# Handover from attention to the feed-forward part: earlier transpose of the down-projection scales, and the first gate/up steps done per 128-row tile

A Trainium2 kernel in raw Bass, reviewed for correctness before it was run.

## The reference

~~~python
import numpy as np
import jax
import jax.numpy as jnp
def _softmax(x, axis=-1):
    return jax.nn.softmax(x, axis=axis)
def _gelu(x):
    return jax.nn.gelu(x, approximate=True)
def _silu(x):
    return jax.nn.silu(x)
def _sigmoid(x):
    return jax.nn.sigmoid(x)
def _layernorm(x, axis=-1, eps=1e-05):
    m = jnp.mean(x, axis=axis, keepdims=True)
    v = jnp.var(x, axis=axis, keepdims=True)
    return (x - m) / jnp.sqrt(v + eps)
def _scatter_add(tgt, idx, src, axis=0):
    return tgt.at[idx].add(src)
def _segment_sum(src, seg, n):
    return jax.ops.segment_sum(src, seg, n)
kernel_name = 'mk_flamingo_gated_d1_seqx_r2_8cf811'
def setup_inputs(seed: int=0):
    np.random.seed(seed)
    _w = jnp.asarray
    def _rec_inputs():
        import jax
        import jax.numpy as jnp
        _rk = jax.random.key(seed)
        x = -0.0005207 + 1.001 * jax.random.normal(jax.random.fold_in(_rk, 1), (2, 2048, 512), jnp.float32)
        _lenS = 2048 - jax.random.randint(jax.random.fold_in(_rk, 7), (2,), 0, max(1, 2048 // 4) + 1, jnp.int32)
        _lenS2 = 77 - jax.random.randint(jax.random.fold_in(_rk, 8), (2,), 0, max(1, 77 // 4) + 1, jnp.int32)
        _ctx_1024P = jax.random.normal(jax.random.fold_in(_rk, 12), (2, 16, 512), jnp.float32)
        _ctx_1024c = jax.random.dirichlet(jax.random.fold_in(_rk, 512), 0.3 * jnp.ones((16,), jnp.float32), (2, 77))
        _ctx_1024t = jnp.einsum('bsk,bkd->bsd', _ctx_1024c, _ctx_1024P)
        _ctx_1024t = _ctx_1024t * jax.lax.rsqrt(jnp.mean(jnp.square(_ctx_1024t)) + 1e-12) * 0.953939
        ctx_1024 = 0.00191187 + 0.999416 * (_ctx_1024t + 0.3 * jax.random.normal(jax.random.fold_in(_rk, 612), (2, 77, 512), jnp.float32))
        _validS = jnp.arange(2048)[None, :] < _lenS[:, None]
        _validS2 = jnp.arange(77)[None, :] < _lenS2[:, None]
        _causal = jnp.tril(jnp.ones((2048, 2048), dtype=bool))
        mask_BxS_ff1 = jnp.where(jnp.ones((2, 2048), dtype=bool), 1.0, 0.0).astype(jnp.float32)
        mask_BxS2_ik0 = jnp.where(jnp.broadcast_to(_validS2[:, :], (2, 77)), 0, 1).astype(jnp.int32)
        _g = jax.random.normal(jax.random.fold_in(_rk, 9001), (2, 1), jnp.float32)
        _g = jnp.sign(_g) * jnp.maximum(jnp.abs(_g), 1.0) + (_g == 0) * 1.0
        g_xattn = _g[0]
        g_ffn = _g[1]
        return (x, ctx_1024, mask_BxS_ff1, mask_BxS2_ik0, g_xattn, g_ffn)
    x, ctx_1024, mask_BxS_ff1, mask_BxS2_ik0, g_xattn, g_ffn = _rec_inputs()
    def _L0_xattn_setup():
        import jax, jax.numpy as jnp
        import numpy as np
        B, F, T, D = (8, 128, 32, 512)
        NEG = -1e+30
        key = jax.random.key(seed)
        ks = jax.random.split(key, 10)
        s = 1.0 / np.sqrt(D)
        return {'features': jax.random.normal(ks[0], (B, F, D), jnp.float32), 'masks': jnp.ones((B, F), jnp.float32), 'textual_features': jax.random.normal(ks[1], (B, T, D), jnp.float32), 'q_masks': jax.random.randint(ks[2], (B, T), 0, 2, jnp.int32), 'Ws': jax.random.normal(ks[3], (D, D), jnp.float32) * s, 'W': jax.random.normal(ks[4], (D, D), jnp.float32) * s, 'w': jax.random.normal(ks[5], (D, 1), jnp.float32) * s, 'b': jax.random.normal(ks[6], (1, D), jnp.float32) * s, 'Wcw': jax.random.normal(ks[7], (1, D), jnp.float32) * s, 'bcw': jnp.zeros((1,), jnp.float32), 'Wcb': jax.random.normal(ks[8], (1, D), jnp.float32) * s, 'bcb': jnp.zeros((1,), jnp.float32)}
    _L0_xattn_all = _L0_xattn_setup()
    _L0_xattn_in = {k: v for k, v in _L0_xattn_all.items() if k in ('Ws', 'W', 'w', 'b', 'Wcw', 'bcw', 'Wcb', 'bcb')}
    del _L0_xattn_all
    def _L0_ffn_setup():
        import jax, jax.numpy as jnp
        import numpy as np
        QMAX = 127.0
        def _ste_round(v):
            return v + jax.lax.stop_gradient(jnp.round(v) - v)
        def _act_fake_quant(x, clip_factor):
            scale = jax.nn.sigmoid(clip_factor) * jnp.max(jnp.abs(x)) / QMAX
            return jnp.clip(_ste_round(x / scale), -QMAX - 1.0, QMAX) * scale
        def _weight_fake_quant(w):
            scale = jnp.max(jnp.abs(w), axis=1, keepdims=True) / QMAX
            return jnp.clip(_ste_round(w / scale), -QMAX - 1.0, QMAX) * scale
        key = jax.random.key(seed)
        k1, k2, k3, k4 = jax.random.split(key, 4)
        B, S, H, I = (8, 4096, 512, 1408)
        return {'x': jax.random.normal(k1, (B, S, H), dtype=jnp.float32), 'clip_x': jnp.full((1,), 4.0, dtype=jnp.float32), 'clip_down': jnp.full((1,), 4.0, dtype=jnp.float32), 'w_gate': jax.random.normal(k2, (I, H), dtype=jnp.float32) * 0.02, 'w_up': jax.random.normal(k3, (I, H), dtype=jnp.float32) * 0.02, 'w_down': jax.random.normal(k4, (H, I), dtype=jnp.float32) * 0.02}
    _L0_ffn_all = _L0_ffn_setup()
    _L0_ffn_in = {k: v for k, v in _L0_ffn_all.items() if k in ('clip_x', 'clip_down', 'w_gate', 'w_up', 'w_down')}
    del _L0_ffn_all
    return {'x': x, 'ctx_1024': ctx_1024, 'mask_BxS_ff1': mask_BxS_ff1, 'mask_BxS2_ik0': mask_BxS2_ik0, 'g_xattn': g_xattn, 'g_ffn': g_ffn, 'L0_xattn_Ws': _L0_xattn_in['Ws'], 'L0_xattn_W': _L0_xattn_in['W'], 'L0_xattn_w': _L0_xattn_in['w'], 'L0_xattn_b': _L0_xattn_in['b'], 'L0_xattn_Wcw': _L0_xattn_in['Wcw'], 'L0_xattn_bcw': _L0_xattn_in['bcw'], 'L0_xattn_Wcb': _L0_xattn_in['Wcb'], 'L0_xattn_bcb': _L0_xattn_in['bcb'], 'L0_ffn_clip_x': _L0_ffn_in['clip_x'], 'L0_ffn_clip_down': _L0_ffn_in['clip_down'], 'L0_ffn_w_gate': _L0_ffn_in['w_gate'], 'L0_ffn_w_up': _L0_ffn_in['w_up'], 'L0_ffn_w_down': _L0_ffn_in['w_down']}
def reference(x, ctx_1024, mask_BxS_ff1, mask_BxS2_ik0, g_xattn, g_ffn, L0_xattn_Ws, L0_xattn_W, L0_xattn_w, L0_xattn_b, L0_xattn_Wcw, L0_xattn_bcw, L0_xattn_Wcb, L0_xattn_bcb, L0_ffn_clip_x, L0_ffn_clip_down, L0_ffn_w_gate, L0_ffn_w_up, L0_ffn_w_down):
    import jax
    import jax.numpy as jnp
    def _L0_xattn_ref(features, masks, textual_features, q_masks, Ws, W, w, b, Wcw, bcw, Wcb, bcb):
        import jax, jax.numpy as jnp
        import numpy as np
        B, F, T, D = (8, 128, 32, 512)
        NEG = -1e+30
        txt_proj = jnp.einsum('btd,de->bte', textual_features, Ws)
        feat_proj = jnp.einsum('bfd,de->bfe', features, W)
        h = jnp.tanh(txt_proj[:, None, :, :] + feat_proj[:, :, None, :] + b[None, None, :, :][..., 0, :])
        rho = jnp.einsum('bftd,d->bft', h, w[:, 0])
        qm = q_masks.astype(jnp.float32)
        rho = rho + (1.0 - qm)[:, None, :] * NEG
        att = jax.nn.softmax(rho, axis=-1)
        txt_h = jnp.einsum('bft,btd->bfd', att, textual_features)
        w_s = jnp.tanh(jnp.einsum('bfd,od->bfo', txt_h, Wcw) + bcw)
        b_s = jnp.tanh(jnp.einsum('bfd,od->bfo', txt_h, Wcb) + bcb)
        return w_s * features + b_s
    def _L0_ffn_ref(x, clip_x, clip_down, w_gate, w_up, w_down):
        import jax, jax.numpy as jnp
        import numpy as np
        QMAX = 127.0
        def _ste_round(v):
            return v + jax.lax.stop_gradient(jnp.round(v) - v)
        def _act_fake_quant(x, clip_factor):
            scale = jax.nn.sigmoid(clip_factor) * jnp.max(jnp.abs(x)) / QMAX
            return jnp.clip(_ste_round(x / scale), -QMAX - 1.0, QMAX) * scale
        def _weight_fake_quant(w):
            scale = jnp.max(jnp.abs(w), axis=1, keepdims=True) / QMAX
            return jnp.clip(_ste_round(w / scale), -QMAX - 1.0, QMAX) * scale
        xq = _act_fake_quant(x, clip_x[0])
        gate = jnp.einsum('bsh,ih->bsi', xq, _weight_fake_quant(w_gate))
        up = jnp.einsum('bsh,ih->bsi', xq, _weight_fake_quant(w_up))
        h = _act_fake_quant(jax.nn.silu(gate) * up, clip_down[0])
        return jnp.einsum('bsi,hi->bsh', h, _weight_fake_quant(w_down))
    x = x + jnp.tanh(g_xattn[0]) * _L0_xattn_ref(_layernorm(x, axis=-1), mask_BxS_ff1, ctx_1024, mask_BxS2_ik0, L0_xattn_Ws, L0_xattn_W, L0_xattn_w, L0_xattn_b, L0_xattn_Wcw, L0_xattn_bcw, L0_xattn_Wcb, L0_xattn_bcb)
    x = x + jnp.tanh(g_ffn[0]) * _L0_ffn_ref(_layernorm(x, axis=-1), L0_ffn_clip_x, L0_ffn_clip_down, L0_ffn_w_gate, L0_ffn_w_up, L0_ffn_w_down)
    return x
_drawn_inputs = setup_inputs
def setup_inputs(seed=0):
    import zlib
    import numpy as np
    out = dict(_drawn_inputs(seed))
    spreads = {}
    factors = {'L0_xattn_b': 8.0}
    for name, (base, spread) in spreads.items():
        noise = np.random.default_rng([zlib.crc32(name.encode()), seed]).standard_normal(out[name].shape)
        drawn = base * np.exp(spread * noise) if base else spread * noise
        out[name] = jnp.asarray(drawn.astype(out[name].dtype))
    for name, factor in factors.items():
        out[name] = (out[name] * factor).astype(out[name].dtype)
    return out
~~~

## The kernel before

This version passed the check below.

Parts that the change does not touch are left out, as marked.

~~~python
import concourse.bass as bass
from concourse import mybir
from contextlib import ExitStack
def flamingo_gated_block(nc, x, ctx_in, q_mask, g_xattn, g_ffn, Ws, W, w, b, Wcw, bcw, Wcb, bcb,
                         clip_x, clip_down, w_gate, w_up, w_down, out, h_spill):
    f32 = mybir.dt.float32
    bf16 = mybir.dt.bfloat16
    i32 = mybir.dt.int32
    ALU = mybir.AluOpType
    ACT = mybir.ActivationFunctionType
    AX = mybir.AxisListType.X
    B, S, D = x.shape
    T = ctx_in.shape[1]
    I = w_gate.shape[0]
    P = 128
    TILES = B * S // P
    EC = D // P
    IC = I // P
    RB = B * S // 512
    QB = S // 512
    BTL = 4
    SLOTS = 6
    SPILLED = RB - SLOTS
    C4 = 4
    TG = -(-T // C4)
    UNITS = 2 * (TG - 2) + 1 + EC
    BODIES = (TG - 1) // 2
    DIRECT = 12
    SUMMED = UNITS - 2
    NEG = -1e30
    PAD = -3e38
    EPS = 1e-5
    QMAX = 127.0
    MAGIC = 12582912.0
# ... lines 35 to 38 left out
    with stack:
        def sb(name, shape, dt=f32):
            return stack.enter_context(nc.sbuf_tensor(name, shape, dt))
        def sem(name):
            return stack.enter_context(nc.semaphore(name))
        big = sb("big", [P, SLOTS * IC * 512])
        XF = TILES * D
        xf = big[:, 0:XF].rearrange("p (t c) -> p t c", t=TILES)
        TH = 4 * C4 * 2 * 512
# ... lines 48 to 60 left out
        wcb_bc = early[:, 1024:1024 + 2 * EC * P].rearrange("p (c k m) -> p c k m", c=2, k=EC)
        wd = sb("wd", [P, IC, D], bf16)
        aux = sb("aux", [P, 7680])
        w_sb = aux[:, 0:2048].rearrange("p (k e) -> p k e", k=EC)
# ... lines 65 to 70 left out
        prod = aux[:, 6656:6656 + 2 * 4 * C4 * TG].rearrange("p (c t n) -> p c t n", c=2, t=BTL)
        sd_bc = aux[:, 4096:4608].rearrange("p (k c) -> p k c", k=EC)
        xqT = aux[:, 0:2048].bitcast(bf16).rearrange("p (s k r) -> p s k r", s=2, k=EC)
        xt = aux[:, 2048:3584].rearrange("p (s c) -> p s c", s=3)
        xu = aux[:, 3584:4608].rearrange("p (s c) -> p s c", s=2)
# ... lines 76 to 78 left out
        y = aux[:, 5632:7168].rearrange("p (s c) -> p s c", s=3)
        scol = aux[:, 7168:7680]
        ident = sb("ident", [P, P])
        identb = sb("identb", [P, P], bf16)
        bcast = sb("bcast", [P, P])
# ... lines 84 to 115 left out
        wsc = sb("wsc", [P, 4])
        sgu = sb("sgu", [P, IC, 2])
        sgux = sb("sgux", [P, IC, 2])
        sd = sb("sd", [P, EC])
        hm = sb("hm", [P, RB * IC])
        ps = stack.enter_context(nc.psum_tensor("ps", [P, 8 * 512], f32))
        def bank(k):
# ... lines 123 to 125 left out
        SCORE, SOFTB, TB, PB, WB = 0, 1, (2, 3), (4, 5), (6, 7)
        FIRST = (4, 5, 6, 7)
# ... lines 128 to 167 left out
        xq_transposed = sem("xq_transposed")
        up_done = sem("up_done")
        xqT_ready = sem("xqT_ready")
        gate_done = sem("gate_done")
        silu_done = sem("silu_done")
        hscale_ready = sem("hscale_ready")
# ... lines 174 to 192 left out
        mstd_step = sem("mstd_step")
        sd_spread = sem("sd_spread")
        max_spread = sem("max_spread")
        max_transposed = sem("max_transposed")
        sd_transposed = sem("sd_transposed")
        scol_ready = sem("scol_ready")
        down_done = sem("down_done")
        block = stack.enter_context(nc.Block())
        order2 = list(range(SPILLED, RB)) + list(range(SPILLED))
        slot2 = [rb % SLOTS for rb in range(SPILLED, RB)] + [SPILLED % SLOTS + k for k in range(SPILLED)]
        cuts = ((0, 3), (3, 6), (6, 9), (9, IC))
        NC = len(cuts)
        GU_BLOCKS, D_BLOCKS = QB + 1, EC // 2
        assert B == 2 and 2 * GU_BLOCKS + 1 == IC and GU_BLOCKS + D_BLOCKS + 1 == RB
        GU_DMAS = 2 * 16
        D_DMAS = 16
        def blocks(eng, part):
# ... lines 210 to 213 left out
            with eng.Fori(GU_BLOCKS, RB - 1) as q:
                part(q, 1, 1, "d", 2 * q, 2 * q - 2 * GU_BLOCKS)
            part(RB - 1, 1, 1, "last", IC + EC - 1, IC - 1)
        def store_out(sp, n):
            rb, j = order2[n // 4], n % 4
# ... lines 219 to 222 left out
        def _(sp):
            def x_block(g, t0=0, t1=BTL):
                tiles = slice(BTL * g + t0, BTL * g + t1)
                sp.dma_start(xf[:, tiles, :], x_tiles[:, tiles, :]).then_inc(x_in[g], 16)
            sp.dma_start(rows16[0:EC, :], w.rearrange("(k p) o -> k (p o)", p=P)).then_inc(cols_in, 16)
# ... lines 228 to 237 left out
            def weight_in(kind, row, job):
                if not (isinstance(job, int) and job == 0):
                    sp.wait_ge(wq_ready, job)
                if kind == "d":
                    sp.dma_start(wstage[:, :], w_down[bass.ds(row * P, P), :]).then_inc(wt_in, 16)
                else:
                    sp.dma_start(wstage[:, 0:D], w_gate[bass.ds(row * P, P), :]).then_inc(wt_in, 16)
                    sp.dma_start(wstage[:, D:2 * D], w_up[bass.ds(row * P, P), :]).then_inc(wt_in, 16)
# ... lines 246 to 248 left out
            with sp.Fori(0, EC) as k:
                weight_in("d", k, k + 2 * GU_BLOCKS)
            weight_in("gu", IC - 1, IC - 1 + EC)
            sp.wait_ge(scored, UNITS * RB)
            for n in range(TILES):
# ... lines 254 to 257 left out
                if 0 <= r < SPILLED:
                    sp.wait_ge(h_ready, IC * (r + 1))
                    cut = slice(*cuts[c])
                    sp.dma_start(h_spill[r][:, cut, :], h_slots[:, r, cut, :]).then_inc(h_stored[r], 16)
            for n in range(TILES):
                q, j = n // 4, n % 4
                rb = order2[q]
                m = TILES + n
                sp.wait_ge(x1_ready, n - 2) if n >= 3 else sp.wait_ge(xu_ready, TILES - 2 + n)
                sp.dma_start(xt[:, m % 3, :], x_rows[(4 * rb + j) * P:(4 * rb + j + 1) * P, :])\
                  .then_inc(xt_in[m % 3], 16)
# ... lines 269 to 271 left out
                if q >= 1 and k < SPILLED and j % 2 == 0:
                    if c == 0:
                        sp.wait_ge(h_stored[k], 16 * NC)
                    sp.wait_ge(hq_ready, 4 * (k + 1))
                    cut = slice(*cuts[c])
                    sp.dma_start(h_slots[:, slot2[k], cut, :], h_spill[k][:, cut, :]).then_inc(h_loaded[k], 16)
            for n in range(TILES - 2, TILES):
# ... lines 279 to 282 left out
        def _(pool):
            nc.gpsimd.memset(ident[:, :], 0.0).then_inc(pool_step, 1)
            nc.gpsimd.memset(wslide[:, :, :], 0.0).then_inc(pool_step, 1)
            pool.wait_ge(pool_step, 2)
            nc.gpsimd.affine_select(out=ident[:, :], in_=ident[:, :], compare_op=ALU.not_equal, fill=1.0,
                                    base=0, pattern=[[-1, P]], channel_multiplier=1).then_inc(pool_step, 1)
            pool.wait_ge(pool_step, 3)
            nc.gpsimd.tensor_copy(identb[:, :], ident[:, :]).then_inc(consts_ready, 1)
            nc.gpsimd.memset(zeros[:, :], 0.0).then_inc(consts_ready, 1)
            nc.gpsimd.memset(crow[:, :, :, :, :], 0.0).then_inc(consts_ready, 1)
# ... lines 293 to 303 left out
            def part(q, bt, prev_bt, kind, job, row):
                first_block = isinstance(q, int) and q == 0
                if first_block:
                    for g in range(4):
                        if g >= 2:
                            pool.wait_ge(scored, g + 1)
                        stationaries(g, g % 2)
                with pool.Fori(2 if first_block else 0, TG // 2) as i:
                    if not first_block:
                        pool.wait_ge(scored, UNITS * q)
# ... lines 314 to 318 left out
        def _(act):
            for i in range(BTL):
                act.wait_ge(xn_transposed, i + 1)
                nc.scalar.activation(xnT0[:, :, i * P:(i + 1) * P], bank((TB + WB)[i]).rearrange("p (k c) -> p k c", k=EC),
                                     ACT.Identity).then_inc(xnT_ready, 1)
            for e in range(2):
# ... lines 325 to 331 left out
            def part(q, bt, prev_bt, kind, job, row):
                for u in range(4):
                    tanh_unit(SUMMED * q + u, u)
                if isinstance(q, int) and q == 0:
                    act.wait_ge(scal_in, 96)
                    nc.scalar.activation(tg[:, :], scal[:, 0:2], ACT.Tanh)
                    nc.scalar.activation(sig[:, :], scal[:, 2:4], ACT.Exp, scale=-1.0).then_inc(gates_ready, 1)
                else:
                    act.wait_ge(shifted, q)
                    nc.scalar.activation(e_sb, e_sb, ACT.Exp).then_inc(exp_done, 1)
# ... lines 342 to 353 left out
                if kind == "last":
                    summed = SUMMED * q + UNITS
                    with act.Fori(1, BODIES) as i:
                        for u in range(4):
                            tanh_unit(4 * i + SUMMED * q + u, u)
                else:
                    with act.Fori(0, 2) as h:
                        for n in range(4, 20):
                            if n == DIRECT:
                                direct_unit(h)
                            else:
                                tanh_unit(SUMMED * q + 15 * h + n - (n > DIRECT), n % 4)
                for e in range(EC):
# ... lines 367 to 386 left out
            def copy_xqT(n):
                rb, j = n // 4, n % 4
                act.wait_ge(xq_transposed, n + 1)
                if rb >= 2 and j == 0:
                    act.wait_ge(up_done, IC * (rb - 1))
                nc.scalar.activation(xqT[:, rb % 2, :, j * P:(j + 1) * P],
                                     bankb(6 + n % 2)[:, 0:D].rearrange("p (k c) -> p k c", k=EC),
                                     ACT.Identity).then_inc(xqT_ready, 1)
            scale_x(0)
            for n in range(4):
# ... lines 397 to 399 left out
            for rb in range(RB):
                for i in range(IC):
                    m = rb * IC + i
                    if rb + 1 < RB and i in (0, 2, 4, 6):
                        scale_x(4 * (rb + 1) + i // 2)
                    act.wait_ge(gate_done, m + 1)
                    if m >= 2:
                        act.wait_ge(h_ready, m - 1)
# ... lines 408 to 434 left out
        def _(dve):
# ... lines 436 to 467 left out
            AHEAD = 1
            STAT = 7 + 2 + 3 * 3
            def row_stats(t):
                v.bn_stats(bn[:, bass.ds(t, 1), :].squeeze(1), xf[:, bass.ds(t, 1), :].squeeze(1)).then_inc(stats_ready, 1)
            def block_stats(q, n, turn, read=True):
# ... lines 473 to 475 left out
                dve.wait_ge(stats_ready, BTL * (q + n))
                chained(STAT * turn, mean_rstd_ops(slice(BTL * q, BTL * (q + n))))
            v.memset(negm[:, :], PAD)
            def normalise(i, s, turn):
# ... lines 480 to 550 left out
            def quantise_weights(kind, job):
                parts, width = (1, I) if kind == "d" else (2, 2 * D)
                lead = 4 * job
                step = width // parts
# ... lines 555 to 558 left out
                elif kind == "last":
                    dve.wait_ge(wt_in, GU_DMAS * (before + 1) + D_DMAS * EC)
                else:
                    dve.wait_ge(wt_in, GU_DMAS * job + GU_DMAS)
                def scaled():
# ... lines 564 to 578 left out
            def keep_scales(kind, row):
                if kind == "d":
                    move(sd[:, bass.ds(row, 1)], wsc[:, 0:1])
                else:
                    move(sgu[:, bass.ds(row, 1), :].squeeze(1), wsc[:, 0:2])
            def copy_weights(kind, job, row):
                dve.wait_ge(wq_transposed, job + 1)
                if kind == "d":
                    move(wd[:, 0:8, bass.ds(row * P, P)], bankb(WB[0]).rearrange("p (j c) -> p j c", j=8))
                    move(wd[:, 8:IC, bass.ds(row * P, P)], bankb(WB[1])[:, 0:(IC - 8) * P]
                         .rearrange("p (j c) -> p j c", j=IC - 8)).then_inc(wq_copied, 1)
                else:
                    move(wgu8[:, :, bass.ds(row * P, P)], bankb(WB[0]).rearrange("p (j c) -> p j c", j=2 * EC))\
                        .then_inc(wq_copied, 1)
            def copy_xnT(i, s):
                dve.wait_ge(xn_transposed, i + 1)
                v.tensor_copy(xnT[:, s, :, :], bank(TB[s]).rearrange("p (k c) -> p k c", k=EC)).then_inc(xnT_ready, 1)
                row_max(i, s)
            def copy_feat(i, s):
                dve.wait_ge(tile_projected, i + 1)
                move(xf[:, bass.ds(i, 1), :], bank(PB[s]).unsqueeze(1)).then_inc(feat_ready, 1)
            def fill(q, bt, i, u):
                g = 2 * i + u // 2
                sum_unit(q, bt, UNITS * q + 4 * i + u, g, u % 2, u, 4 if isinstance(i, int) and i == 0 else 3)
            def body(q, bt, i):
                for u in range(4):
                    fill(q, bt, i, u)
            def dve_part(q, bt, prev_bt, kind, job, row):
# ... lines 607 to 609 left out
                if first_block:
# ... lines 611 to 622 left out
                    sum_unit(0, 0, 3, 1, 1, 3)
                else:
                    fill(q, bt, 0, 0)
                    fill(q, bt, 0, 1)
# ... lines 627 to 630 left out
                if first_block:
                    dve.wait_ge(mask_in, 16 * C4)
                    for j in range(C4):
                        n = (T - j + C4 - 1) // C4
                        rows = slice(32 * j, 32 * j + n)
                        v.tensor_scalar(negm[rows, :], maski[rows, :], -NEG, NEG, ALU.mult, ALU.add)
                    dve.wait_ge(crow_projected, 1)
                    dve.wait_ge(consts_ready, 3)
                    cr = bank(TB[0])[:, 0:2 * B * T].rearrange("p (n t) -> p n t", t=T)
                    for j in range(C4):
                        n = (T - j + C4 - 1) // C4
                        last = v.tensor_copy(crow[:, :, :, j, 0:n].rearrange("p c b g -> p (c b) g"), cr[:, :, j:T:C4])
                    last.then_inc(crow_ready, 1)
                if last_block:
# ... lines 645 to 660 left out
                    copy_weights("gu", job, row)
                    v.tensor_copy(sd_bc, sd[:, :].unsqueeze(2).to_broadcast([P, EC, P])).then_inc(sd_spread, 1)
                    with dve.Fori(5, BODIES) as i:
                        body(q, bt, i)
                else:
                    if first_block:
                        for g in range(2 + AHEAD, RB):
                            dve.wait_ge(x_in[g], 16)
                    with dve.Fori(0, 2) as h:
# ... lines 670 to 673 left out
                                if 4 + n != DIRECT:
                                    fill(q, bt, 4 * h + 1 + n // 4, n % 4)
                                if first_block and n < per:
                                    row_stats(h * per + (ahead + n))
                        tile = BTL * (q + 1) + 2 * h
                        turn = 1 if first_block else 2
                        normalise(tile, 0, turn)
                        units(0, 4)
                        copy_xnT(tile, 0)
                        normalise(tile + 1, 1, turn)
                        units(4, 8)
                        copy_xnT(tile + 1, 1)
                        quantise_weights(wkind, job + h)
                        keep_scales(wkind, row + h)
                        units(8, 12)
                        copy_feat(tile, 0)
                        units(12, 14)
                        copy_weights(wkind, job + h, row + h)
                        units(14, 16)
                        copy_feat(tile + 1, 1)
                if first_block:
                    block_stats(2, RB - 2, 2, read=False)
                elif not last_block:
                    soft_sums(q - 1, prev_bt)
                for e in range(EC):
                    dve.wait_ge(scored, UNITS * q + 4 * BODIES - 3 + e)
                    for j in range(C4):
                        t = 4 * 2 * BODIES + j
                        last = v.tensor_scalar(th[:, e, j, 0, :].rearrange("p (t c) -> p t c", t=BTL),
                                               xf[:, bass.ds(BTL * q, BTL), e * P:(e + 1) * P],
                                               atxt[:, e, bt * T + t:bt * T + t + 1], None, ALU.add)
                    last.then_inc(sums_ready, 1)
                for e in range(EC):
                    last = v.tensor_scalar(th_last[:, e, :].rearrange("p (t c) -> p t c", t=BTL),
                                           xf[:, bass.ds(BTL * q, BTL), e * P:(e + 1) * P],
                                           atxt[:, e, bt * T + T - 1:bt * T + T], None, ALU.add)
                last.then_inc(sums_ready, 1)
            blocks(dve, dve_part)
            soft_rho(RB - 1, B - 1)
            soft_shift(RB - 1)
            soft_sums(RB - 1, B - 1)
            dve.wait_ge(soft_step, 3 * RB)
            link(v.reciprocal(den[:, :], den[:, :]))
            v.tensor_tensor(num[:, :, :], num[:, :, :], den[:, :].unsqueeze(1).to_broadcast([P, 2, TILES]), ALU.mult)\
             .then_inc(soft_done, 1)
            dve.wait_ge(ws_ready, 1)
            link(v.tensor_tensor(ta[:, :], gate_ws[:, 0, :], rstd[:, :], ALU.mult))
            link(v.tensor_scalar(resA[:, :], ta[:, :], tg[:, 0:1], 1.0, ALU.mult, ALU.add))
            link(v.tensor_tensor(resB[:, :], resA[:, :], resA[:, :], ALU.mult))
            link(v.tensor_tensor(resB[:, :], resB[:, :], var[:, :], ALU.mult))
            link(v.tensor_scalar(resB[:, :], resB[:, :], EPS, None, ALU.add))
            for op in rsqrt_ops(alpha[:, :], resB[:, :], tb[:, :]):
                link(op())
            link(v.tensor_tensor(alpha[:, :], alpha[:, :], resA[:, :], ALU.mult))
            link(v.tensor_tensor(tb[:, :], mstd[:, :], alpha[:, :], ALU.mult))
            def scale_of(src, c, turn):
                link(v.tensor_reduce(gmax[:, 0:1], src, AX, ALU.max, apply_absolute_value=True))
                v.tensor_copy(bcast[:, :], gmax[:, 0:1].to_broadcast([P, P])).then_inc(max_spread, 1)
                dve.wait_ge(max_transposed, turn)
                link(v.tensor_reduce(gmax[:, 1:2], bank(6)[:, 0:P], AX, ALU.max))
                link(v.tensor_scalar(gmax[:, 2:3], gmax[:, 1:2], sig[:, c:c + 1], 1.0 / QMAX, ALU.mult, ALU.mult))
                link(v.reciprocal(gmax[:, 3:4], gmax[:, 2:3]))
            scale_of(tb[:, :], 0, 1)
            link(v.tensor_scalar(alpha[:, :], alpha[:, :], gmax[:, 3:4], None, ALU.mult))
            link(v.scalar_tensor_tensor(beta[:, :], mean[:, :], -1.0, alpha[:, :], ALU.mult, ALU.mult))
            v.tensor_scalar(sgux[:, :, :], sgu[:, :, :], gmax[:, 2:3], None, ALU.mult).then_inc(alpha_ready, 1)
            def quantise_x(n):
                dve.wait_ge(xu_ready, n + 1)
                link(v.tensor_scalar(xu[:, n % 2, :], xu[:, n % 2, :], MAGIC, MAGIC + QMAX, ALU.add, ALU.min))
                if n >= 2:
                    dve.wait_ge(xq_transposed, n - 1)
                v.tensor_scalar(xq[:, n % 2, :], xu[:, n % 2, :], MAGIC - QMAX - 1.0, MAGIC, ALU.max, ALU.subtract)\
                 .then_inc(xq_ready, 1)
            for n in range(4):
                quantise_x(n)
            link(v.tensor_tensor(tb[:, :], ta[:, :], mean[:, :], ALU.mult))
            link(v.tensor_tensor(tb[:, :], gate_ws[:, 1, :], tb[:, :], ALU.subtract))
            link(v.tensor_scalar(resB[:, :], tb[:, :], tg[:, 0:1], None, ALU.mult))
            dve.wait_ge(sd_transposed, 1)
            v.tensor_copy(scol, bank(TB[0])).then_inc(scol_ready, 1)
            for rb in range(RB):
                for i in range(IC):
                    m = rb * IC + i
                    if rb + 1 < RB and i in (1, 3, 5, 7):
                        quantise_x(4 * (rb + 1) + i // 2)
                    dve.wait_ge(silu_done, m + 1)
                    dve.wait_ge(up_done, m + 1)
                    if rb >= SLOTS and i == 0:
                        dve.wait_ge(h_stored[rb - SLOTS], 16 * NC)
                    v.scalar_tensor_tensor(h_slots[:, rb % SLOTS, i, :], bank(3 + m % 3), sgux[:, i, 1:2],
                                           sg[:, m % 2, :], ALU.mult, ALU.mult).then_inc(h_ready, 1)
                    dve.wait_ge(h_ready, m + 1)
                    v.tensor_reduce(hm[:, m:m + 1], h_slots[:, rb % SLOTS, i, :], AX, ALU.max,
                                    apply_absolute_value=True).then_inc(dve_step, 1)
                    steps[0] += 1
            dve.wait_ge(dve_step, steps[0])
            scale_of(hm[:, :], 1, 2)
            v.tensor_scalar(scol, scol, gmax[:, 2:3], tg[:, 1:2], ALU.mult, ALU.mult).then_inc(hscale_ready, 1)
            dve.wait_ge(hscale_ready, 1)
            def clip_low(q, j):
                rows = slice(j * P, (j + 1) * P)
                dve.wait_ge(hu_ready, 4 * q + j + 1)
                if q >= 2:
                    dve.wait_ge(down_done, 4 * (q - 2) + j + 1)
                v.tensor_scalar(hq[:, q % 2, :, rows], h_slots[:, slot2[q], :, rows], MAGIC - QMAX - 1.0, MAGIC,
                                ALU.max, ALU.subtract).then_inc(hq_low, 1)
            def clip_high(q, j):
                rows = slice(j * P, (j + 1) * P)
                dve.wait_ge(hq_low, 4 * q + j + 1)
                v.tensor_scalar(hq[:, q % 2, :, rows], hq[:, q % 2, :, rows], QMAX, None, ALU.min)\
                 .then_inc(hq_ready, 1)
            for j in range(4):
                clip_low(0, j)
                clip_high(0, j)
            for q in range(RB):
                for j in range(4):
                    n = 4 * q + j
                    if q + 1 < RB:
                        clip_low(q + 1, j)
                    dve.wait_ge(down_done, n + 1)
                    if n >= 3:
                        dve.wait_ge(out_stored[n % 3], 16 * (n // 3))
                    v.tensor_tensor(y[:, n % 3, :], bank(n % 6), scol, ALU.mult).then_inc(y_scaled, 1)
                    if q + 1 < RB:
                        clip_high(q + 1, j)
                    dve.wait_ge(y_scaled, n + 1)
                    dve.wait_ge(x1_ready, n + 1)
                    v.tensor_tensor(y[:, n % 3, :], y[:, n % 3, :], x1[:, n % 4, :], ALU.add).then_inc(y_ready, 1)
        @block.tensor
        def _(pe):
            mm = nc.tensor.matmul
            def transpose_rows(i, s, bk):
                pe.wait_ge(xn_ready, i + 1)
                for k in range(EC):
                    last = nc.tensor.transpose(bank(bk)[:, k * P:(k + 1) * P], xn[:, s, k * P:(k + 1) * P],
                                               ident[:, :])
                last.then_inc(xn_transposed, 1)
            def project_rows(i, s, e):
# ... lines 812 to 814 left out
                for k in range(EC):
                    last = mm(bank(PB[s])[:, e * P:(e + 1) * P], w_sb[:, k, e * P:(e + 1) * P],
                              xnT[:, s, k, :], start=(k == 0), stop=(k == EC - 1))
                if e == EC - 1:
                    last.then_inc(tile_projected, 1)
            pe.wait_ge(consts_ready, 1)
            pe.wait_ge(cols_in, 64)
            nc.tensor.transpose(bank(SOFTB)[:, 0:4 * EC], rows16[:, :], ident[0:4 * EC, 0:4 * EC]).then_inc(cols_transposed, 1)
            pe.wait_ge(cols_ready, 1)
            pe.wait_ge(text_in, 16)
            for k in range(EC):
                for bt in range(B):
                    col = (k % 2) * B * T + bt * T
                    last = nc.tensor.transpose(bank(k // 2)[:, col:col + T], txt[:, bt, k * P:(k + 1) * P],
                                               ident[0:T, 0:T])
            last.then_inc(txt_transposed, 1)
            def project_text(half):
                for e in range(2 * half, 2 * half + 2):
                    for k in range(EC):
                        last = mm(bank(half)[:, (e % 2) * B * T:(e % 2 + 1) * B * T],
                                  ws_sb[:, k, e * P:(e + 1) * P], txtT[:, k, :], start=(k == 0), stop=(k == EC - 1))
                last.then_inc(txt_projected, 1)
            def project_first(e):
                for k in range(EC):
                    last = mm(bank(FIRST[e]), w_sb[:, k, e * P:(e + 1) * P], xnT0[:, k, :], start=(k == 0),
                              stop=(k == EC - 1))
                last.then_inc(tile_projected, 1)
# ... lines 842 to 844 left out
            for i in range(BTL):
                transpose_rows(i, i, (TB + WB)[i])
            pe.wait_ge(w_in, 16)
            pe.wait_ge(xnT_ready, BTL)
# ... lines 849 to 854 left out
            for c in range(2):
                for k in range(EC):
                    last = mm(bank(TB[0])[:, c * B * T:(c + 1) * B * T], wcb_bc[:, c, k, :], txtT[:, k, :],
                              start=(k == 0), stop=(k == EC - 1))
            last.then_inc(crow_projected, 1)
            pe.wait_ge(atxt_ready, EC)
            pe.wait_ge(consts_ready, 2)
            def open_scores(q):
                if not (isinstance(q, int) and q == 0):
                    pe.wait_ge(rho_copied, q)
                for j in range(C4):
                    mm(bank(SCORE)[32 * j:32 * j + 32, :], zeros[:, :], w_sb[:, 0, :], start=True, stop=True,
                       skip_group_check=True)
            def score_unit(n, grp, half, slot, wslot):
# ... lines 869 to 871 left out
                for e in range(2):
                    for j in range(C4):
                        last = mm(bank(SCORE)[32 * j:32 * j + 32, :], wst[:, wslot, 2 * half + e, :],
                                  th[:, slot, j, e, :], start=False, stop=True, skip_group_check=True)
                last.then_inc(scored, 1)
            def score_last(n, grp, wslot):
                pe.wait_ge(wst_ready, grp + 1)
                pe.wait_ge(tanh_done, n + 1)
                for e in range(EC):
                    last = mm(bank(SCORE)[0:32, :], wst[:, wslot, e, :], th_last[:, e, :], start=False, stop=True,
                              skip_group_check=True)
                last.then_inc(scored, 1)
            def transpose_scores(q):
                pe.wait_ge(rho_copied, q + 1)
                for t in range(BTL):
                    last = nc.tensor.transpose(bank(SOFTB)[:, t * P:(t + 1) * P], rho_sb[:, t * P:(t + 1) * P],
                                               ident[:, :])
                last.then_inc(rho_transposed, 1)
            def transpose_weights(kind, job):
                pe.wait_ge(wq_ready, job + 1)
                if kind == "d":
                    chunks = [(c // 8, (c % 8) * P, c * P) for c in range(IC)]
                else:
                    chunks = [(0, (2 * k + g) * P, g * D + k * P) for k in range(EC) for g in range(2)]
                for bk, col, src in chunks:
                    last = nc.tensor.transpose(bankb(WB[bk])[:, col:col + P], wq_sb[:, src:src + P], identb[:, :])
                last.then_inc(wq_transposed, 1)
            def body(q, i, units=range(4)):
                for u in units:
                    score_unit(UNITS * q + 4 * i + u, TG * q + 2 * i + u // 2, u % 2, u, u // 2)
            def part(q, bt, prev_bt, kind, job, row):
                last_block = kind == "last"
                wkind = kind
                open_scores(q)
                if not (isinstance(q, int) and q == 0):
                    transpose_scores(q - 1)
                if isinstance(q, int) and q == 0:
                    for u in range(4):
                        score_unit(u, u % 2, u // 2, u, u % 2)
                else:
                    body(q, 0)
                if last_block:
                    for i in range(1, 4):
                        body(q, i)
                    transpose_weights("gu", job)
                    with pe.Fori(4, BODIES) as i:
                        body(q, i)
                else:
                    with pe.Fori(0, 2) as h:
                        tile = BTL * (q + 1) + 2 * h
                        transpose_rows(tile, 0, TB[0])
                        body(q, 4 * h + 1)
                        transpose_rows(tile + 1, 1, TB[1])
                        for u in range(4):
                            body(q, 4 * h + 2, (u,))
                            project_rows(tile, 0, u)
                        transpose_weights(wkind, job + h)
                        for u in range(4):
                            body(q, 4 * h + 3, (u,))
                            project_rows(tile + 1, 1, u)
                        body(q, 4 * h + 4)
                pe.wait_ge(wst_ready, TG * q + TG - 1)
                for e in range(EC):
                    pe.wait_ge(tanh_done, UNITS * q + 4 * BODIES + 1 + e)
                    for j in range(C4):
                        last = mm(bank(SCORE)[32 * j:32 * j + 32, :], wst[:, 0, e, :], th[:, e, j, 0, :], start=False,
                                  stop=True, skip_group_check=True)
                    last.then_inc(scored, 1)
                score_last(UNITS * q + UNITS - 1, TG * q + TG - 1, 1)
            blocks(pe, part)
            transpose_scores(RB - 1)
            pe.wait_ge(sd_spread, 1)
            for j in range(EC):
                last = nc.tensor.transpose(bank(TB[0])[:, j * P:(j + 1) * P], sd_bc[:, j, :], ident[:, :])
            last.then_inc(sd_transposed, 1)
            pe.wait_ge(max_spread, 1)
            nc.tensor.transpose(bank(6)[:, 0:P], bcast[:, :], ident[:, :]).then_inc(max_transposed, 1)
            def transpose_xq(n):
                pe.wait_ge(xq_ready, n + 1)
                if n >= 2:
                    pe.wait_ge(xqT_ready, n - 1)
                for k in range(EC):
                    last = nc.tensor.transpose(bankb(6 + n % 2)[:, k * P:(k + 1) * P],
                                               xq[:, n % 2, k * P:(k + 1) * P], identb[:, :])
                last.then_inc(xq_transposed, 1)
            pe.wait_ge(alpha_ready, 1)
            pe.wait_ge(wq_copied, IC + EC)
            for n in range(4):
                transpose_xq(n)
            pe.wait_ge(scol_ready, 1)
            for rb in range(RB):
                pe.wait_ge(xqT_ready, 4 * (rb + 1))
                for i in range(IC):
                    m = rb * IC + i
                    for g in range(2):
                        if m >= 3:
                            pe.wait_ge(silu_done if g == 0 else h_ready, m - 2)
                        for k in range(EC):
                            last = mm(bank(3 * g + m % 3), wgu8[:, 2 * k + g, i * P:(i + 1) * P],
                                      xqT[:, rb % 2, k, :], start=(k == 0), stop=(k == EC - 1))
                        last.then_inc(up_done if g else gate_done, 1)
                    if rb + 1 < RB and i in (2, 4, 6, 8):
                        transpose_xq(4 * (rb + 1) + i // 2 - 1)
            pe.wait_ge(max_spread, 2)
            nc.tensor.transpose(bank(6)[:, 0:P], bcast[:, :], ident[:, :]).then_inc(max_transposed, 1)
            pe.wait_ge(hscale_ready, 1)
            for q in range(RB):
                for j in range(4):
                    n = 4 * q + j
                    if n >= 6:
                        pe.wait_ge(y_scaled, n - 5)
                    pe.wait_ge(hq_ready, n + 1)
                    for i in range(IC):
                        last = mm(bank(n % 6), hq[:, q % 2, i, j * P:(j + 1) * P], wd[:, i, :],
                                  start=(i == 0), stop=(i == IC - 1))
                    last.then_inc(down_done, 1)
_INS = ['x', 'ctx_1024', 'mask_BxS2_ik0', 'g_xattn', 'g_ffn', 'L0_xattn_Ws', 'L0_xattn_W', 'L0_xattn_w',
        'L0_xattn_b', 'L0_xattn_Wcw', 'L0_xattn_bcw', 'L0_xattn_Wcb', 'L0_xattn_bcb', 'L0_ffn_clip_x',
        'L0_ffn_clip_down', 'L0_ffn_w_gate', 'L0_ffn_w_up', 'L0_ffn_w_down']
def kernel(**inputs):
    import numpy as _np
    import concourse.bacc as _bacc
    from concourse import mybir as _mybir
    from concourse.bass_utils import run_bass_kernel_spmd as _run
    nc = _bacc.Bacc("TRN2", target_bir_lowering=False, num_devices=1)
    arrays, args = {}, []
    for name in _INS:
        a = _np.ascontiguousarray(inputs[name])
        arrays[f"in_{name}_dram"] = a
        args.append(nc.dram_tensor(f"in_{name}_dram", a.shape, _mybir.dt.from_np(a.dtype), kind="ExternalInput").ap())
    shape = arrays["in_x_dram"].shape
    out = nc.dram_tensor("out_0_dram", shape, _mybir.dt.float32, kind="ExternalOutput").ap()
    ffn = arrays["in_L0_ffn_w_gate_dram"].shape[0]
    spill = nc.dram_tensor("hidden_spill", (2, 128, ffn // 128, 512), _mybir.dt.float32, kind="Internal").ap()
    flamingo_gated_block(nc, *args, out, spill)
    r = _run(nc, [arrays], core_ids=[0])
    return r.results[0]["out_0_dram"]
~~~

## The change

The change shortens the gap in TensorE's work between the attention phase and the gate/up matmuls. The spread of the down-projection scales is now transposed inside the last attention block, and VectorE copies it to `scol` right after the softmax sums, so bank 2 is free sooner. The first three gate/up steps of row block 0 are then computed per 128-row tile by `first_rows`. Each tile's matmuls start once its quantised transpose reaches `xqT`, instead of waiting for all four tiles.

~~~diff
--- before.py
+++ after.py
@@ -715,8 +715,10 @@
             dve.wait_ge(soft_step, 3 * RB)
             link(v.reciprocal(den[:, :], den[:, :]))
             v.tensor_tensor(num[:, :, :], num[:, :, :], den[:, :].unsqueeze(1).to_broadcast([P, 2, TILES]), ALU.mult)\
              .then_inc(soft_done, 1)
+            dve.wait_ge(sd_transposed, 1)
+            v.tensor_copy(scol, bank(TB[0])).then_inc(scol_ready, 1)
             dve.wait_ge(ws_ready, 1)
             link(v.tensor_tensor(ta[:, :], gate_ws[:, 0, :], rstd[:, :], ALU.mult))
             link(v.tensor_scalar(resA[:, :], ta[:, :], tg[:, 0:1], 1.0, ALU.mult, ALU.add))
             link(v.tensor_tensor(resB[:, :], resA[:, :], resA[:, :], ALU.mult))
@@ -748,10 +750,8 @@
                 quantise_x(n)
             link(v.tensor_tensor(tb[:, :], ta[:, :], mean[:, :], ALU.mult))
             link(v.tensor_tensor(tb[:, :], gate_ws[:, 1, :], tb[:, :], ALU.subtract))
             link(v.tensor_scalar(resB[:, :], tb[:, :], tg[:, 0:1], None, ALU.mult))
-            dve.wait_ge(sd_transposed, 1)
-            v.tensor_copy(scol, bank(TB[0])).then_inc(scol_ready, 1)
             for rb in range(RB):
                 for i in range(IC):
                     m = rb * IC + i
                     if rb + 1 < RB and i in (1, 3, 5, 7):
@@ -915,8 +915,12 @@
                         body(q, i)
                     transpose_weights("gu", job)
                     with pe.Fori(4, BODIES) as i:
                         body(q, i)
+                    pe.wait_ge(sd_spread, 1)
+                    for j in range(EC):
+                        last = nc.tensor.transpose(bank(TB[0])[:, j * P:(j + 1) * P], sd_bc[:, j, :], ident[:, :])
+                    last.then_inc(sd_transposed, 1)
                 else:
                     with pe.Fori(0, 2) as h:
                         tile = BTL * (q + 1) + 2 * h
                         transpose_rows(tile, 0, TB[0])
@@ -939,14 +943,11 @@
                     last.then_inc(scored, 1)
                 score_last(UNITS * q + UNITS - 1, TG * q + TG - 1, 1)
             blocks(pe, part)
             transpose_scores(RB - 1)
-            pe.wait_ge(sd_spread, 1)
-            for j in range(EC):
-                last = nc.tensor.transpose(bank(TB[0])[:, j * P:(j + 1) * P], sd_bc[:, j, :], ident[:, :])
-            last.then_inc(sd_transposed, 1)
             pe.wait_ge(max_spread, 1)
             nc.tensor.transpose(bank(6)[:, 0:P], bcast[:, :], ident[:, :]).then_inc(max_transposed, 1)
+            FIRST_STEPS = 3
             def transpose_xq(n):
                 pe.wait_ge(xq_ready, n + 1)
                 if n >= 2:
                     pe.wait_ge(xqT_ready, n - 1)
@@ -955,14 +956,27 @@
                                                xq[:, n % 2, k * P:(k + 1) * P], identb[:, :])
                 last.then_inc(xq_transposed, 1)
             pe.wait_ge(alpha_ready, 1)
             pe.wait_ge(wq_copied, IC + EC)
-            for n in range(4):
-                transpose_xq(n)
+            def first_rows(t):
+                pe.wait_ge(xqT_ready, t + 1)
+                cols = slice(t * P, (t + 1) * P)
+                for i in range(FIRST_STEPS):
+                    for g in range(2):
+                        for k in range(EC):
+                            last = mm(bank(3 * g + i)[:, cols], wgu8[:, 2 * k + g, i * P:(i + 1) * P],
+                                      xqT[:, 0, k, cols], start=(k == 0), stop=(k == EC - 1))
+                        if t == BTL - 1:
+                            last.then_inc(up_done if g else gate_done, 1)
             pe.wait_ge(scol_ready, 1)
+            transpose_xq(0)
+            for t in range(1, BTL):
+                transpose_xq(t)
+                first_rows(t - 1)
+            first_rows(BTL - 1)
             for rb in range(RB):
                 pe.wait_ge(xqT_ready, 4 * (rb + 1))
-                for i in range(IC):
+                for i in range(FIRST_STEPS if rb == 0 else 0, IC):
                     m = rb * IC + i
                     for g in range(2):
                         if m >= 3:
                             pe.wait_ge(silu_done if g == 0 else h_ready, m - 2)
~~~

## The check

The check is the build for the chip, then a run in the instruction-level simulator with its race detector on. The run must end, and the outputs must be finite and agree with the reference within bounds. The ways it can end:

A. it passes
B. a data race: two accesses to the same memory (SBUF, PSUM or DRAM) that nothing orders, a PSUM bank conflict among them
C. a semaphore race: a wait that different increments can meet, or an increment or clear that is not ordered with a wait and can change what the wait sees
D. deadlock or hang: instructions wait on each other for ever, whether the build finds the cycle, the simulator stops, or the run times out
E. NaN or inf turns up in an output or on the way
F. wrong values: finite, but they differ from the reference by more than the check allows
G. a read of memory that was never written or still holds another tile's data, or an access out of bounds
H. the build refuses the kernel: no space, an operand or instruction that the hardware rules do not allow, or a check of the builder such as low-precision accumulation
I. the chip stops the program with an error

## The review, before the run

**Constants.** RB = 8, IC = 11, EC = 4, BTL = 4, TG = 20, BODIES = 9. SCORE is bank 0, SOFTB bank 1, TB banks 2 and 3, PB banks 4 and 5, WB banks 6 and 7.

**Scale transpose in the last block.** TensorE waits `sd_spread` after its `Fori(4, BODIES)`. VectorE raises `sd_spread` after `copy_weights("gu", job, row)`, which needs only the earlier `transpose_weights`, so there is no cycle. The last block's visible code calls no `transpose_rows`, so bank 2 has no other user there. The open score group is in bank 0, so a start in bank 2 does not clear its bits. `sd_bc` shares bytes with `xu` slot 1, but that slot is written only after `alpha_ready`, which follows `max_transposed` and so the transposes. Safe.

**`scol` written earlier.** `scol` is `aux[7168:7680]` and `prod` is `aux[6656:7296]`, so 128 columns overlap. The copy comes after `dve.wait_ge(soft_step, 3 * RB)`, which also guards the final read of `num`, so the reduction of `prod` has ended. `y` ends at 7168. Bank 2 is overwritten by gate step 2 only after `pe.wait_ge(scol_ready, 1)`. Safe.

**Accumulation in `first_rows`.** Each (i, g, tile) group runs k = 0..3 to its end before another start touches that bank. A later tile's start clears the bank's written bits but not its data (the Trainium skill, "PSUM — Partial Sum Buffer"), and the finished columns are not accumulated again. `project_rows` already fills a bank this way. Safe.

**`gate_done` and `up_done`.** The increments are made only when `t == BTL - 1`, giving three of each in order i = 0, 1, 2. Step m = 3 waits `silu_done` or `h_ready` >= 1 before reusing banks 0 and 3. Counts match.

**Prologue order.** TensorE runs T0, T1, F0, T2, F1, T3, F2, F3, where T is `transpose_xq` and F is `first_rows`. F(t) needs `xqT_ready` >= t + 1, and T2 and T3 need 1 and 2. `copy_xqT(n)` needs only `xq_transposed` >= n + 1. No cycle here. ScalarE writes other columns of `xqT` slot 0 than those TensorE is reading.

**Transposes for the next row block: the least trusted place.** The main loop is now `for i in range(FIRST_STEPS if rb == 0 else 0, IC)`. Its body holds more than matmuls. It also holds `if rb + 1 < RB and i in (2, 4, 6, 8): transpose_xq(4 * (rb + 1) + i // 2 - 1)`.

For rb = 0 the trips are i = 3..10, so the trip i = 2 is gone. That trip issued `transpose_xq(4)`, and `first_rows` does not issue it. Row block 0 therefore issues n = 5, 6, 7 only.

Counting `xq_transposed`: 4 after the prologue, then 5, 6 and 7 after n = 5, 6 and 7.
- `copy_xqT(4)` waits for 5, which n = 5 meets. It copies stale bank 6 (tile 2) into slot 1.
- `copy_xqT(5)` and `copy_xqT(6)` wait for 6 and 7, which are met one transpose late.
- `copy_xqT(7)` waits for 8, which does not arrive in row block 0.

At rb = 1 TensorE executes `pe.wait_ge(xqT_ready, 4 * (rb + 1))`, that is 8. Only seven copies can have ended. The next `xq_transposed` increment would be `transpose_xq(8)`, at i = 2 of rb = 1, behind that wait. ScalarE waits for TensorE and TensorE for ScalarE. VectorE then stalls on `silu_done` or `up_done`. This does not depend on timing.

**Could a race be reported earlier?** T6 rewrites bank 6 after `xqT_ready` >= 5, so after `copy_xqT(4)`. T7 rewrites bank 7 after `xqT_ready` >= 6. `quantise_x(6)` writes `xq` slot 0 after `xq_transposed` >= 5, and T5 itself waited `xq_ready` >= 6. `quantise_x(7)` rewrites slot 1 after 6. All are ordered, and each of these semaphores has one incrementing engine in this phase. The stale tile is finite, and no output depending on it is stored before the stop.

Chances: A 2%, B 2%, C 1%, D 92%, E 0.5%, F 1.5%, G 0.5%, H 0.4%, I 0.1%.

Forecast: D

## The result

The version deadlocked.

~~~text
DeadlockException: Deadlock detected!
simulate(): machine quiescent with 6 timeline(s) still parked — deadlock:
  core 0 I-10474: parked on SemWait { wait: SyncWait { sync_type: semaphore, id: 155, ant_name: Some("xqT_ready"), wait_mode: sem_ge_imm, wait_value: Some(8), wait_reg: None }, receive_overhead_ns: 12 }
  core 0 I-11821: parked on SemWait { wait: SyncWait { sync_type: semaphore, id: 96, ant_name: Some("barrier_Pool_Activation_PE_DVE_SP_gather"), wait_mode: sem_ge_imm, wait_value: Some(4), wait_reg: None }, receive_overhead_ns: 8 }
  core 0 I-123: parked on SemWait { wait: SyncWait { sync_type: semaphore, id: 123, ant_name: Some("h_ready"), wait_mode: sem_ge_imm, wait_value: Some(11), wait_reg: None }, receive_overhead_ns: 0 }
  core 0 I-1408: parked on SemWait { wait: SyncWait { sync_type: semaphore, id: 153, ant_name: Some("xq_transposed"), wait_mode: sem_ge_imm, wait_value: Some(8), wait_reg: None }, receive_overhead_ns: 8 }
  core 0 I-1410: parked on DeviceAcquire { device: Engine { engine: Activation, component: WAIT_STAGE }, role: OTHER, parts: DeviceParts { mask: 65535, mode: 0 } }
  core 0 I-7412: parked on SemWait { wait: SyncWait { sync_type: semaphore, id: 157, ant_name: Some("silu_done"), wait_mode: sem_ge_imm, wait_value: Some(11), wait_reg: None }, receive_overhead_ns: 11 }
  Core 0: PE waits for ACT, ACT waits for PE.
  The program has branches, so an instruction said to be still to come may never run.
  Core 0: PE is stuck at I-10474 (EventSemaphore, just before kernel.py:984): xqT_ready (Sem155) is 7 and must be >= 8. ACT I-1408 (Activation, kernel.py:392) would add 1, but ACT is stuck at it; 24 more instructions would add to it.
  Core 0: ACT is stuck at I-1408 (Activation, kernel.py:392): xq_transposed (Sem153) is 7 and must be >= 8. PE I-10509 (Matmult, kernel.py:955) would add 1, but comes 29 instructions after I-10474, where PE is stuck; 23 more instructions would add to it.
  Core 0: SP is stuck at I-123 (DMACopy, kernel.py:261): h_ready (Sem123) is 10 and must be >= 11. DVE I-7413 (TensorScalarPtr, kernel.py:763) would add 1, but comes 1 instruction after I-7412, where DVE is stuck; 77 more instructions would add to it.
  Core 0: PL is stuck at I-11821 (EventSemaphore): barrier_Pool_Activation_PE_DVE_SP_gather (Sem96) is 0 and must be >= 4. SP I-11818 (Drain, just after kernel.py:220) would add 1, but comes 107 instructions after I-123, where SP is stuck; 3 more instructions would add to it.
[cut]
~~~

## The repair

A later version passed the same check. Against the failing version:

~~~diff
--- before.py
+++ after.py
@@ -978,20 +978,21 @@
                 for i in range(FIRST_STEPS if rb == 0 else 0, IC):
                     m = rb * IC + i
                     for g in range(2):
                         if m >= 3:
                             pe.wait_ge(silu_done if g == 0 else h_ready, m - 2)
                         for k in range(EC):
                             last = mm(bank(3 * g + m % 3), wgu8[:, 2 * k + g, i * P:(i + 1) * P],
                                       xqT[:, rb % 2, k, :], start=(k == 0), stop=(k == EC - 1))
                         last.then_inc(up_done if g else gate_done, 1)
-                    if rb + 1 < RB and i in (2, 4, 6, 8):
-                        transpose_xq(4 * (rb + 1) + i // 2 - 1)
+                    turns = (max(2, FIRST_STEPS) if rb == 0 else 2, 4, 6, 8)
+                    if rb + 1 < RB and i in turns:
+                        transpose_xq(4 * (rb + 1) + turns.index(i))
             pe.wait_ge(max_spread, 2)
             nc.tensor.transpose(bank(6)[:, 0:P], bcast[:, :], ident[:, :]).then_inc(max_transposed, 1)
             pe.wait_ge(hscale_ready, 1)
             for q in range(RB):
                 for j in range(4):
                     n = 4 * q + j
                     if n >= 6:
                         pe.wait_ge(y_scaled, n - 5)
                     pe.wait_ge(hq_ready, n + 1)
~~~

## Why

**The fault.** Two lines of TensorE's main loop cause it together. The changed line is `for i in range(FIRST_STEPS if rb == 0 else 0, IC):`, with `FIRST_STEPS = 3`. The unchanged line in its body is `if rb + 1 < RB and i in (2, 4, 6, 8):`, which calls `transpose_xq(4 * (rb + 1) + i // 2 - 1)`.

The new `first_rows` takes over the gate/up matmuls of steps 0, 1 and 2 of row block 0. The old step 2 also issued `transpose_xq(4)`, the first tile of row block 1. With trips 3 to 10 in row block 0, only i = 4, 6 and 8 match, so n = 5, 6 and 7 are issued and n = 4 never is.

**The counts.**
- The prologue raises `xq_transposed` to 4. Row block 0 adds three, so it ends at 7.
- `copy_xqT(n)` waits `act.wait_ge(xq_transposed, n + 1)`. The waits of `copy_xqT(4)`, (5) and (6) for 5, 6 and 7 are met by the transposes of n = 5, 6 and 7. Seven copies end, so `xqT_ready` is 7.
- `copy_xqT(7)` waits for 8.

**Order in code.** On TensorE, `pe.wait_ge(xqT_ready, 4 * (rb + 1))` for rb = 1 needs 8. It stands before `transpose_xq(8)`, the next increment of `xq_transposed`, which is at i = 2 of that row block. On ScalarE, the wait of `copy_xqT(7)` stands before that copy's own increment, which would be the eighth of `xqT_ready`. TensorE therefore waits for `copy_xqT(7)`, and `copy_xqT(7)` waits for a transpose behind TensorE's wait.

**The tool agrees in every count.**
- It reports `xqT_ready (Sem155) is 7 and must be >= 8` and `xq_transposed (Sem153) is 7 and must be >= 8`.
- Copies 7 to 31 are 25 increments: the named one and "24 more".
- The transposes left in the code are those of rb = 1 to 6, four each: the named one and "23 more".

The other engines are followers. VectorE waits for `silu_done` >= 11, at step m = 10. SP waits for `h_ready` >= 11, which is `IC * (r + 1)` for r = 0. Pool waits at the final barrier.

**The repair.** `turns = (max(2, FIRST_STEPS) if rb == 0 else 2, 4, 6, 8)` gives (3, 4, 6, 8) in row block 0. `turns.index(i)` numbers the tiles 0 to 3, so n = 4, 5, 6, 7 are issued at i = 3, 4, 6, 8. In later row blocks the tuple is (2, 4, 6, 8) and the index equals the old `i // 2 - 1`. `xq_transposed` reaches 8 within row block 0.

This is a cure. In the failing version `copy_xqT(4)` read bank 6 while it still held tile 2, so lowering waits to fit the counts would, even where it removed the hang, have left that wrong data in `xqT` slot 1 (not run). The repair supplies the missing transpose itself.

All the lines of the repair serve this one purpose. The earlier `scol` copy, the moved scale transpose and the matmuls and increments in `first_rows` were left as they were. The repaired version passed with them, so none of them had to change.

The repair fits `FIRST_STEPS = 3`. With 4 the tuple would be (4, 4, 6, 8), `index(4)` would be 0, and n = 5 would be lost in the same way (not run).

**Not settled.** ScalarE's lines that call `copy_xqT` for later row blocks are left out, so the step at which copy 7 stands cannot be read there; VectorE's wait for `silu_done` >= 11, with `h_ready` at 10, places it after the tenth increment of `silu_done` and before the eleventh. The stale tile follows from the code; no run shows its values. The tool's text is cut before it explains VectorE.

## On a chip

Yes: both waits are plain semaphore counts that the program can never reach, so TensorE and ScalarE would stop on a chip as well, whatever the timing. This rests on the code's counts and on the Trainium skill, "Debugging Trainium Hangs", which names an unsatisfiable set of semaphore waits as a cause of a kernel hang, which ends in an execution timeout (reported as `NRT_TIMEOUT` or status 1204); no chip run is shown.

## The review in hindsight

The forecast was right in letter and cause. The step that decided it was reading the whole body of the shortened loop: "Its body holds more than matmuls." From there it listed the trips left in row block 0, found that "the trip i = 2 is gone", and carried `xq_transposed` to 7 and `xqT_ready` to 7 against two waits for 8. The tool printed exactly these numbers.

It also placed the next increment, `transpose_xq(8)`, behind TensorE's wait, which turned a missing increment into a proven cycle. It then checked that no race would be reported first, by following banks 6 and 7 and the two `xq` slots through the transposes that remained.

At least two closed items rest on unprinted code: that `xu` slot 1 "is written only after `alpha_ready`" depends on the body of `scale_x`, and that the wait on `soft_step` shows the reduction of `prod` to have ended depends on the body of `soft_sums`; both are left out. Nothing turned on them.

## What to carry to other kernels

When the first trips of a loop are peeled off or moved, list everything the loop body does on those trips, including work for a later stage that is tied to a trip number, and check that the new code does each item. Then count each semaphore the body raises over the whole loop against the waits of the next stage. A missing increment may leave the early waits met by later increments, so the hang appears some steps after the trip that was lost, and stale data may already have been copied.
